# A change to a kernel

A Trainium2 kernel in raw Bass. Each change is traced through the code before it is run; then its result is given, and at the end why.

## The inputs

From the reference program:

~~~python
kernel_name = 'mk_gnn_resnorm_d1_gnn_r64_036fb8'
_drawn_inputs = setup_inputs
def setup_inputs(seed: int=0):
    np.random.seed(seed)
    _w = jnp.asarray
    def _rec_inputs():
        import jax
        import jax.numpy as jnp
        _gk = jax.random.key(seed)
        x = -0.0002117 + 1 * jax.random.normal(jax.random.fold_in(_gk, 1), (50000, 512), jnp.float32)
        _s = jax.random.randint(jax.random.fold_in(_gk, 2), (6250,), 0, 50000, jnp.int32)
        _d = jax.random.randint(jax.random.fold_in(_gk, 3), (6250,), 0, 50000, jnp.int32)
        _loop = jnp.arange(50000, dtype=jnp.int32)
        src = jnp.concatenate([_s, _d, _loop])
        dst = jnp.concatenate([_d, _s, _loop])
        _o = jnp.argsort(dst, stable=True)
        src = src[_o]
        dst = dst[_o]
        return (x, src, dst)
    x, src, dst = _rec_inputs()
    def _L0_gnn_setup():
        import jax, jax.numpy as jnp
        import numpy as np
        N_NODES = 50000
        N_EDGES = 1500000
        D = 512
        LN_EPS = 1e-05
        def _layer_norm(x, gamma, beta):
            mu = jnp.mean(x, axis=-1, keepdims=True)
            var = jnp.mean(jnp.square(x - mu), axis=-1, keepdims=True)
            return (x - mu) * jax.lax.rsqrt(var + LN_EPS) * gamma + beta
        key = jax.random.key(seed)
        ks = jax.random.split(key, 8)
        scale = 1.0 / np.sqrt(D)
        return {'node_feature': jax.random.normal(ks[0], (N_NODES, D), dtype=jnp.float32), 'edge_index': jax.random.randint(ks[1], (2, N_EDGES), 0, N_NODES, dtype=jnp.int32), 'W_l': jax.random.uniform(ks[2], (D, D), jnp.float32, -scale, scale), 'b_l': jnp.zeros((D,), jnp.float32), 'W_r': jax.random.uniform(ks[3], (D, D), jnp.float32, -scale, scale), 'gamma': jnp.ones((D,), jnp.float32), 'beta': jnp.zeros((D,), jnp.float32)}
    _L0_gnn_all = _L0_gnn_setup()
    _L0_gnn_in = {k: v for k, v in _L0_gnn_all.items() if k in ('W_l', 'b_l', 'W_r', 'gamma', 'beta')}
    del _L0_gnn_all
    return {'x': x, 'src': src, 'dst': dst, 'L0_gnn_W_l': _L0_gnn_in['W_l'], 'L0_gnn_b_l': _L0_gnn_in['b_l'], 'L0_gnn_W_r': _L0_gnn_in['W_r'], 'L0_gnn_gamma': _L0_gnn_in['gamma'], 'L0_gnn_beta': _L0_gnn_in['beta']}
def setup_inputs(seed=0):
    import zlib
    import numpy as np
    out = dict(_drawn_inputs(seed))
    spreads = {'L0_gnn_b_l': (0.0, 0.1), 'L0_gnn_gamma': (1.0, 0.2), 'L0_gnn_beta': (0.0, 0.28)}
    factors = {}
    for name, (base, spread) in spreads.items():
        noise = np.random.default_rng([zlib.crc32(name.encode()), seed]).standard_normal(out[name].shape)
        drawn = base * np.exp(spread * noise) if base else spread * noise
        out[name] = jnp.asarray(drawn.astype(out[name].dtype))
    for name, factor in factors.items():
        out[name] = (out[name] * factor).astype(out[name].dtype)
    return out
~~~

## The kernel

This version passes the check below. Parts that the changes do not touch are left out, as marked.

~~~python
import concourse.bass as bass
from concourse import mybir
from contextlib import ExitStack
LANES = 128
PAIR = 2
UNROLL = 6
WINDOW = 128
STRIDE = 120
RUN = WINDOW - STRIDE + 1
FAR = 1 << 20
class Step:
    def __init__(self, at, total, reg=None):
        self.at, self.total, self.reg = at, total, reg
    def plus(self, k):
        return Step(self.at + k, self.total, self.reg)
    def exists(self):
        return self.reg is not None or 0 <= self.at < self.total
    def times(self, m, k):
        if self.reg is None:
            return m * self.at + k
        return self.reg * (m * UNROLL) + (m * self.at + k)
    def slot(self, n):
        return self.at % n
    def turn(self, n, m=1, k=0):
        if self.reg is None:
            return m * (self.at // n) + k
        return self.reg * (m * (UNROLL // n)) + (m * (self.at // n) + k)
def run_steps(eng, total, ahead, behind, body):
    loops = max(total - 1 - ahead - UNROLL, 0) // UNROLL
    for at in range(-ahead, UNROLL):
        body(Step(at, total))
    if loops:
        with eng.Fori(0, loops) as reg:
            for u in range(UNROLL):
                body(Step(UNROLL + u, total, reg))
    for at in range(UNROLL + UNROLL * loops, total + behind):
        body(Step(at, total))
def gnn_kernel(nc, x, src, dst, w_l, b_l, w_r, gamma, beta, out):
    f32, f32r, i32 = mybir.dt.float32, mybir.dt.float32r, mybir.dt.int32
    ALU, ACT, AX = mybir.AluOpType, mybir.ActivationFunctionType, mybir.AxisListType
    N, D = x.shape
    E = src.shape[0]
    KC = D // LANES
    EPS = 1e-5
    GROUP = PAIR * LANES
    NG = -(-N // GROUP)
    P = max(p for p in range(1, LANES + 1) if E % p == 0)
    C = E // P
    MORE = max(E - N, 0)
    NA = max(-(-MORE // (PAIR * STRIDE)), 1)
    ROWS = NA * PAIR * STRIDE + WINDOW
    BODIES = NG // UNROLL
    PER_BODY = -(-C // BODIES)
    QUOTA = [PER_BODY * (u + 1) // UNROLL - PER_BODY * u // UNROLL for u in range(UNROLL)]
    CPAD = PER_BODY * -(-NG // UNROLL)
# ... lines 56 to 63 stand in the diff
        def sb(name, shape, dt=f32):
            return ctx.enter_context(nc.sbuf_tensor(name, shape, dt))
        def sem(name):
            return ctx.enter_context(nc.semaphore(name))
        wl_hi, wl_lo = sb("wl_hi", [LANES, KC, D], f32r), sb("wl_lo", [LANES, KC, D], f32r)
        wr_hi, wr_lo = sb("wr_hi", [LANES, KC, D], f32r), sb("wr_lo", [LANES, KC, D], f32r)
        ws_hi, ws_lo = sb("ws_hi", [LANES, KC, D], f32r), sb("ws_lo", [LANES, KC, D], f32r)
        bias_l, bias_r, bias_s = sb("bias_l", [LANES, D]), sb("bias_r", [LANES, D]), sb("bias_s", [LANES, D])
        ident, ones = sb("ident", [LANES, LANES]), sb("ones", [LANES, LANES])
        eps1, eps4 = sb("eps1", [LANES, 1]), sb("eps4", [LANES, 1])
        X = sb("x_rows", [LANES, UNROLL, PAIR, D])
        G = sb("src_rows", [LANES, 2, PAIR, D])
# ... lines 76 to 105 stand in the diff
        STG = sb("rec_stage", [P, UNROLL, max(QUOTA), 4], i32)
        tail_rec = sb("tail_rec", [1, (ROWS - MORE) * 3], i32)
# ... lines 108 to 114 stand in the diff
        PR = [ctx.enter_context(nc.psum_tensor(f"pR{t}", [LANES, D], f32)) for t in range(PAIR)]
        PZ = [PL, PR]
        s_w, s_edges, s_small = sem("weights_in"), sem("edges_in"), sem("small_in")
        s_pad, s_id0, s_const = sem("edge_pads_set"), sem("ident_zeroed"), sem("constants_set")
        s_wT, s_wdone, s_bias, s_setup = sem("weights_T"), sem("weights_split"), sem("bias_psum"), sem("setup_done")
        s_chain, s_viol, s_flagp, s_flag = sem("dve_setup_chain"), sem("violations"), sem("flag_psum"), sem("flag_set")
        s_passed = sem("waits_passed")
        s_tail, s_pool0 = sem("tail_written"), sem("pool_setup_chain")
# ... lines 123 to 125 left out
        b_bn, b_var, b_sd, b_rs, b_nm = (sem("b_x_" + n) for n in ("bn", "var", "sd", "rs", "nm"))
        b_zn, b_T, b_xt, b_hi, b_lo, b_z = (sem("b_" + n) for n in ("z_rows", "z_T_psum", "z_T", "hi", "lo", "product"))
        b_t, b_y, b_ybn, b_yvar, b_ysd, b_yrs, b_ynm, b_out = (
            sem("b_" + n) for n in ("biased", "y", "y_bn", "y_var", "y_sd", "y_rs", "y_nm", "out"))
        b_stage = sem("b_records_staged")
        b_sc = [sem(f"b_scattered{i}") for i in range(UNROLL)]
# ... lines 132 to 144 stand in the diff
        g_dve, g_act, g_pe = sem("g_dve"), sem("g_act"), sem("g_pe")
        g_in, g_st = sem("g_rows_in"), sem("g_stored")
        block = ctx.enter_context(nc.Block())
        def wide(ap, n):
            return ap.to_broadcast([ap.shape[0], n])
        def node_rows(dram, s):
            if s.reg is None:
                base = min(s.at * GROUP, N - GROUP)
                rows = dram[base:base + GROUP, :]
            else:
                rows = dram[bass.ds(s.times(GROUP, 0), GROUP), :]
            return rows.rearrange("(p t) d -> p t d", t=PAIR)
        def windows(s):
            def one(t):
                if s.reg is None:
                    b = s.at * PAIR * STRIDE + t * STRIDE
                    return dense[b:b + WINDOW, :]
                return dense[bass.ds(s.times(PAIR * STRIDE, t * STRIDE), WINDOW), :]
            return [one(t) for t in range(PAIR)]
        def b_done(eng):
# ... lines 165 to 170 stand in the diff
        def when_fast(eng, fast, general):
            eng.wait_ge(s_flag, 1)
            bad = eng.value_load(flag[0:1, 0:1], min_val=0, max_val=4 * E)
# ... lines 174 to 192 left out
        def _(sp):
# ... lines 194 to 205 left out
            for shifted, k in ((e_next, 1), (e_run, RUN + 1)):
                sp.dma_start(shifted[0:P - 1, :],
                             dst[k:k + (P - 1) * C].rearrange("(p c) -> p c", c=C)).then_inc(s_edges, 16)
                sp.dma_start(shifted[P - 1:P, 0:C - k],
                             dst[k + (P - 1) * C:E].rearrange("(p c) -> p c", p=1)).then_inc(s_edges, 16)
            sp.dma_start(e_prev[1:P, :], dst[C - 1:E - 1].rearrange("(p c) -> p c", c=C)).then_inc(s_edges, 16)
            sp.dma_start(e_prev[0:1, 1:C], dst[0:C - 1].rearrange("(p c) -> p c", p=1)).then_inc(s_edges, 16)
            def b_load(s):
                if s.plus(-UNROLL).exists():
                    sp.wait_ge(b_y, s.plus(-UNROLL).times(PAIR, PAIR))
# ... lines 216 to 221 stand in the diff
            def b_store(s):
                sp.wait_ge(b_out, s.times(PAIR, PAIR))
# ... lines 224 to 229 stand in the diff
                if s.plus(-2).exists():
# ... lines 231 to 254 stand in the diff
                sp.wait_ge(s_setup, 1)
                sp.wait_ge(s_pool0, 2)
                zero = S2[:, :]
# ... lines 258 to 277 left out
        def _(pool):
# ... lines 279 to 285 left out
                               base=0, pattern=[[-1, LANES]], channel_multiplier=1)
            pool.iota(e_no[:, :], pattern=[[1, C]], base=0, channel_multiplier=C)
            pool.iota(IDX[:, 0, 0, 0:1], pattern=[[0, 1]], base=0, channel_multiplier=1).then_inc(s_const, 1)
            pool.memset(tail_rec[:, :], FAR)
            pool.memset(STG[:, :, :, :], 0).then_inc(s_pool0, 1)
# ... lines 291 to 297 stand in the diff
                    pool.wait_ge(b_sc[u], s.turn(UNROLL, 16 * q))
                cols = slice(col, col + q) if s.reg is None else bass.ds(col, q)
                pool.tensor_copy(STG[:, u, 0:q, :], REC[:, cols, :]).then_inc(b_stage, 1)
# ... lines 301 to 306 left out
            def step_b(s):
# ... lines 308 to 310 left out
                if n.exists():
                    for t in range(PAIR):
                        pool.wait_ge(b_hi, n.times(PAIR, t + 1))
                        if s.plus(-1).exists():
                            pool.wait_ge(b_z, s.plus(-1).times(PAIR, t + 1))
                        pool.tensor_tensor(XL[:, n.slot(2), t, :], XT[:, n.slot(2), t, :],
                                           XH[:, n.slot(2), t, :].bitcast(f32), ALU.subtract).then_inc(b_lo, 1)
            def gather(to, rows, idx, done):
# ... lines 319 to 342 stand in the diff
                        pool.indirect_dma_start(
# ... lines 344 to 354 stand in the diff
                    wait_alone(pool, g_ld, k * 32 + 32)
                    gather(G[0:P, 0, 0, :], x[:, :], IDX[0:P, 0, 0, 0:1], g_gat)
                    wait_alone(pool, g_dve, CHUNK_DVE(k, EDGE_DVE))
# ... lines 358 to 363 left out
        def _(dve):
# ... lines 365 to 423 left out
            for full, hi, lo in ((flat(scaled[0]), wl_hi, wl_lo), (flat(scaled[1]), wr_hi, wr_lo),
                                 (flat(G), ws_hi, ws_lo)):
                link(v.tensor_copy(hi[:, :, :], full))
                v.tensor_tensor(lo[:, :, :], full, hi[:, :, :].bitcast(f32), ALU.subtract)
            dve.wait_ge(s_bias, 1)
            v.tensor_scalar(bias_l[:, :], PS[0][:, :], 0.5, None, ALU.mult)
            link(v.tensor_scalar(bias_r[:, :], PL[0][:, :], 0.5, None, ALU.mult))
# ... lines 431 to 443 stand in the diff
            def y_aggr(s, t, bn_done, var_done):
                wait_alone(dve, bn_done, s.times(PAIR, t + 1))
                v.bn_aggr(ys[1][:, s.slot(2), t, :], ys[0][:, s.slot(2), t, :]).then_inc(var_done, 1)
            def step_b(s):
                n, e = s.plus(3), s.plus(-1)
                slot = s.slot(2)
                def total(t):
# ... lines 451 to 462 stand in the diff
                        dve.wait_ge(b_ld[n.slot(UNROLL)], n.turn(UNROLL, 16, 16))
                        if s.plus(1).exists():
                            dve.wait_ge(b_zn, s.plus(1).times(PAIR, PAIR))
                    v.bn_stats(xs[0][:, n.slot(2), t, :], X[:, n.slot(UNROLL), t, :]).then_inc(b_bn, 1)
                if s.exists():
                    total(0)
# ... lines 469 to 474 stand in the diff
                if s.exists():
                    total(1)
                if n.exists():
# ... lines 478 to 492 left out
                if s.exists():
                    y_aggr(s, 0, b_ybn, b_yvar)
                if n.exists():
                    minus_mean(xs, n, b_rs, b_nm)
# ... lines 497 to 584 stand in the diff
                    def then(ins):
                        seen[0] += 1
                        ins.then_inc(g_dve, 1)
                        wait_alone(dve, g_dve, at(seen[0]))
# ... lines 589 to 651 left out
        def _(act):
            a = nc.scalar
            def sqrt(sd, mv, slot, eps, ready, value, done):
                act.wait_ge(ready, value)
                a.activation(sd[:, slot, :], mv[:, slot, :, 1], ACT.Sqrt, bias=eps[:, 0:1]).then_inc(done, 1)
            def normalized(to, rows, st, slot, t):
                return a.activation(to, rows, ACT.Identity, bias=st[4][:, slot, t:t + 1],
                                    scale=st[3][:, slot, t:t + 1])
            def step_b(s):
# ... lines 661 to 671 left out
                if y.exists():
# ... lines 673 to 675 left out
                    for t in range(PAIR):
                        normalized(O[:, y.slot(2), t, :], Y[:, y.slot(2), t, :], ys, y.slot(2), t).then_inc(b_out, 1)
                if e.exists():
                    sqrt(ys[2], ys[1], e.slot(2), eps4, b_yvar, e.times(PAIR, PAIR), b_ysd)
                if n.exists():
                    act.wait_ge(b_nm, n.times(1, 1))
# ... lines 682 to 719 stand in the diff
                    a.activation(gs[2][0:P, 0, 0:1], gs[1][0:P, 0, 0, 1:2], ACT.Sqrt,
                                 bias=eps1[0:P, 0:1]).then_inc(g_act, 1)
                    act.wait_ge(g_dve, CHUNK_DVE(k, 6))
                    a.activation(ZG[0:P, 0, 0, :], G[0:P, 0, 0, :], ACT.Identity, bias=gs[4][0:P, 0, 0:1],
                                 scale=gs[3][0:P, 0, 0:1]).then_inc(g_act, 1)
# ... lines 725 to 741 left out
        def _(pe):
            m_ = nc.tensor
            def chunk(b, k):
                return b[:, k * LANES:(k + 1) * LANES]
            def product(bank, hi, lo, w_hi, w_lo, wait_hi, wait_lo, start=True, stop=True):
# ... lines 747 to 758 left out
            for w, full in enumerate((G, ZG)):
                for k in range(KC):
# ... lines 761 to 763 left out
                    for o in range(KC):
                        last = m_.transpose(chunk(bank, o), chunk(full[:, o // PAIR, o % PAIR, :], k), ident[:, :])
# ... lines 766 to 772 left out
            def transposed(bank, rows):
                for k in range(KC):
                    last = m_.transpose(chunk(bank, k), chunk(rows, k), ident[:, :])
                return last
            def step_b(s):
                n = s.plus(1)
                if n.exists():
                    for t in range(PAIR):
# ... lines 781 to 783 left out
                        transposed(PT[t], ZX[:, n.slot(2), t, :]).then_inc(b_T, 1)
                if s.exists():
                    for t in range(PAIR):
                        if s.plus(-2).exists():
                            pe.wait_ge(b_t, s.plus(-2).times(PAIR, t + 1))
                        product(PZ[s.slot(2)][t][:, :], XH[:, s.slot(2), t, :], XL[:, s.slot(2), t, :], ws_hi, ws_lo,
# ... lines 790 to 800 stand in the diff
                            m_.matmul(chunk(PS[t], k), chunk(ZG[:, m.slot(2), t, :], k),
                                      SEL[:, m.slot(2), t, :], start=True, stop=False)
# ... lines 803 to 828 stand in the diff
                    pe.wait_ge(g_dve, CHUNK_DVE(k, 2))
                    m_.matmul(PT[0][0:P, 0:P], DB[0:P, 0, 0, 0:P], ident[0:P, 0:P],
# ... lines 831 to 866 left out
~~~

## The check

Each version is built for the chip and then run in the instruction-level simulator with its race detector on. The run must end, and the outputs must be finite and agree with the reference within bounds. A version can fail by a data race, a semaphore race, a deadlock, NaN or inf, wrong values, a read of memory that it has not written, or a refusal by the build. The simulator fills memory that was never written with NaN and refuses most reads of bytes that still belong to an earlier tile.

## Change 1, to the kernel above

~~~diff
--- before.py
+++ after.py
@@ -56,8 +56,10 @@
     SUMW = D + 4
     NT = -(-N // LANES)
     SROWS = LANES * -(-(N + LANES) // LANES)
+    STATW = D + 2
+    assert C <= D
     dense = nc.dram_tensor("dense_edges", (ROWS, 3), i32, kind="Internal").ap()
-    sums = nc.dram_tensor("pass_b_sums", (N, D), f32, kind="Internal").ap()
+    sums = nc.dram_tensor("pass_b_sums", (N, STATW), f32, kind="Internal").ap()
     table = nc.dram_tensor("sum_table", (SROWS, SUMW), f32, kind="Internal").ap()
     ctx = ExitStack()
     with ctx:
@@ -76,30 +78,30 @@
         ZX = sb("z_rows", [LANES, 2, PAIR, D])
         ZG = sb("z_src", [LANES, 2, PAIR, D])
         XT = sb("z_T", [LANES, 2, PAIR, D])
-        T = sb("sums", [LANES, 2, PAIR, D])
+        T = sb("sums", [LANES, UNROLL, PAIR, STATW])
         XH, XL = sb("z_T_hi", [LANES, 2, PAIR, D], f32r), sb("z_T_lo", [LANES, 2, PAIR, D], f32r)
         SH, SL = sb("mean_T_hi", [LANES, D], f32r), sb("mean_T_lo", [LANES, D], f32r)
         Y = sb("y_rows", [LANES, 2, PAIR, D])
         O = sb("out_rows", [LANES, 2, PAIR, D])
         SEL = sb("same_dst", [LANES, 2, PAIR, LANES])
         DB = sb("dst_wide", [LANES, 2, PAIR, LANES])
-        def stats(name):
+        def stats(name, slots=2):
+            both = sb(name + "_rs_nm", [LANES, slots, PAIR, 2])
             return (sb(name + "_bn", [LANES, 2, PAIR, 6]), sb(name + "_mv", [LANES, 2, PAIR, 2]),
-                    sb(name + "_sd", [LANES, 2, PAIR]), sb(name + "_rs", [LANES, 2, PAIR]),
-                    sb(name + "_nm", [LANES, 2, PAIR]))
-        xs, gs, ys = stats("xst"), stats("gst"), stats("yst")
+                    sb(name + "_sd", [LANES, 2, PAIR]), both[:, :, :, 0], both[:, :, :, 1], both, slots)
+        xs, gs, ys = stats("xst", UNROLL), stats("gst"), stats("yst")
         IDX = sb("edge_idx", [LANES, UNROLL, PAIR, 3], i32)
         NID = sb("node_idx", [LANES, UNROLL, PAIR], i32)
         DCF = sb("dst_f", [LANES, UNROLL, PAIR])
-        CNT, RC = sb("count", [LANES, UNROLL, PAIR]), sb("rcount", [LANES, UNROLL, PAIR])
+        CNT, RC = sb("count", [LANES, 2, PAIR]), sb("rcount", [LANES, 2, PAIR])
         slot_far = sb("slot_far", [LANES, PAIR])
         lane_no = sb("lane_no", [LANES, 1])
         earlier = sb("earlier", [LANES, LANES])
-        e_d, e_s = sb("e_dst", [P, C], i32), sb("e_src", [P, C], i32)
-        e_next, e_prev = sb("e_next", [P, C], i32), sb("e_prev", [P, C], i32)
-        e_run, e_no = sb("e_run", [P, C], i32), sb("e_no", [P, C], i32)
-        f_a, f_b, f_v = sb("f_a", [P, C]), sb("f_b", [P, C]), sb("f_v", [P, C])
-        f_nl = sb("f_nl", [P, C])
+        def copy_of_list(i):
+            return T[0:P, 2 + i // PAIR, i % PAIR, 0:C]
+        e_d, e_s, e_next = (copy_of_list(i).bitcast(i32) for i in range(3))
+        e_prev, e_run, e_no = (sb(name, [P, C], i32) for name in ("e_prev", "e_run", "e_no"))
+        f_a, f_b, f_v, f_nl = (copy_of_list(i) for i in range(4, 8))
         v_sum = sb("v_sum", [P, 1])
         flag = sb("flag", [1, 1], i32)
         REC = sb("records", [P, CPAD, 4], i32)
@@ -108,7 +110,7 @@
         gcol, bcol = sb("gamma_col", [LANES, KC]), sb("beta_col", [LANES, KC])
         blrow = sb("bl_row", [1, D])
         S2 = sb("sum_rows", [LANES, SUMW])
-        bwide = T[:, 1, :, :].rearrange("p t (k c) -> p (t k) c", c=LANES)
+        bwide = T[:, 1, 0, 0:D].rearrange("p (k c) -> p k c", c=LANES)
         PT = [ctx.enter_context(nc.psum_tensor(f"pT{t}", [LANES, D], f32)) for t in range(PAIR)]
         PS = [ctx.enter_context(nc.psum_tensor(f"pS{t}", [LANES, D], f32)) for t in range(PAIR)]
         PL = [ctx.enter_context(nc.psum_tensor(f"pL{t}", [LANES, D], f32)) for t in range(PAIR)]
@@ -132,13 +134,14 @@
         a_idx = [sem(f"a_idx_in{i}") for i in range(UNROLL)]
         a_gx = [sem(f"a_x_gathered{i}") for i in range(UNROLL)]
         a_gg = [sem(f"a_src_gathered{i}") for i in range(UNROLL)]
-        a_gt = [sem(f"a_sums_gathered{i}") for i in range(2)]
+        a_gt = [sem(f"a_sums_gathered{i}") for i in range(UNROLL)]
         a_st = [sem(f"a_out_scattered{i}") for i in range(2)]
+        b_stat = sem("b_x_stats_kept")
         a_bn, a_var, a_sd, a_rs, a_nm = (sem("a_in_" + n) for n in ("bn", "var", "sd", "rs", "nm"))
         a_prep, a_D, a_sel, a_cnt, a_cnt1, a_rc = (
-            sem("a_" + n) for n in ("dst_ready", "dst_psum", "same_dst", "cnt", "cnt1", "rcount"))
-        a_nx, a_zx, a_zg, a_U, a_hi, a_lo, a_z = (
-            sem("a_" + n) for n in ("in_mean_rs", "z_rows", "z_src", "diff_sum_T", "hi", "lo", "product"))
+            sem("a_" + n) for n in ("dst_ready", "dst_psum", "same_dst", "count_psum", "count", "rcount"))
+        a_zx, a_zg, a_U, a_hi, a_lo, a_z = (
+            sem("a_" + n) for n in ("z_rows", "z_src", "diff_sum_T", "hi", "lo", "product"))
         a_t1, a_y, a_ybn, a_yvar, a_ysd, a_yrs, a_ynm, a_out = (
             sem("a_" + n) for n in ("total", "y", "y_bn", "y_var", "y_sd", "y_rs", "y_nm", "out"))
         g_zero, g_ld, g_gat, g_add = sem("g_zeroed"), sem("g_edges_in"), sem("g_gathered"), sem("g_added")
@@ -165,6 +168,8 @@
             for i in range(2):
                 eng.wait_ge(b_st[i], 16 * len(range(i, NG, 2)))
                 eng.wait_ge(b_ts[i], 16 * len(range(i, NG, 2)))
+        def scatters(i):
+            return PER_BODY * (i // UNROLL) + sum(QUOTA[:i % UNROLL]) < C
         def wait_alone(eng, semaphore, value):
             eng.wait_ge(semaphore, value)
             eng.sem_inc(s_passed, 1)
@@ -216,6 +221,7 @@
                 sp.dma_start(X[:, s.slot(UNROLL), :, :], node_rows(x, s)).then_inc(b_ld[s.slot(UNROLL)], 16)
             def b_store_sums(s):
                 sp.wait_ge(b_t, s.times(PAIR, PAIR))
+                sp.wait_ge(b_stat, s.times(1, 1))
                 if s.at == NG - 1:
                     sp.wait_ge(b_ts[s.plus(-1).slot(2)], s.plus(-1).turn(2, 16, 16))
                 sp.dma_start(node_rows(sums, s), T[:, s.slot(2), :, :]).then_inc(b_ts[s.slot(2)], 16)
@@ -224,6 +230,14 @@
                 if s.at == NG - 1:
                     sp.wait_ge(b_st[s.plus(-1).slot(2)], s.plus(-1).turn(2, 16, 16))
                 sp.dma_start(node_rows(out, s), O[:, s.slot(2), :, :]).then_inc(b_st[s.slot(2)], 16)
+            def a_load(n):
+                old = n.plus(-UNROLL)
+                if old.exists():
+                    sp.wait_ge(a_prep, old.times(1, 1))
+                    for done in (a_gx, a_gg, a_gt):
+                        wait_alone(sp, done[n.slot(UNROLL)], n.turn(UNROLL, 16 * PAIR))
+                for t, rows in enumerate(windows(n)):
+                    sp.dma_start(IDX[:, n.slot(UNROLL), t, :], rows).then_inc(a_idx[n.slot(UNROLL)], 16)
             def step_b(s):
                 if s.plus(5).exists():
                     b_load(s.plus(5))
@@ -231,24 +245,22 @@
                     b_store(s.plus(-2))
                 if s.exists():
                     b_store_sums(s)
+                if s.at == NG - 2 and s.reg is None:
+                    sp.wait_ge(s_tail, 16)
+                    for u in range(UNROLL):
+                        sp.wait_ge(b_sc[u], 16 * QUOTA[u] * len([i for i in range(u, NG, UNROLL) if scatters(i)]))
+                    for n in range(min(5, NA)):
+                        a_load(Step(n, NA))
             def step_a(s):
-                n = s.plus(4)
-                if n.exists():
-                    old = n.plus(-UNROLL)
-                    if old.exists():
-                        wait_alone(sp, a_gt[old.slot(2)], old.turn(2, 16 * PAIR, 16 * PAIR))
-                    for t, rows in enumerate(windows(n)):
-                        sp.dma_start(IDX[:, n.slot(UNROLL), t, :], rows).then_inc(a_idx[n.slot(UNROLL)], 16)
+                n = s.plus(5)
+                if n.exists() and (s.reg is not None or s.at >= 0):
+                    a_load(n)
             def fast():
                 sp.wait_ge(s_pool0, 2)
                 sp.dma_start(dense[MORE:ROWS, :].rearrange("(a r) c -> a (r c)", a=1),
                              tail_rec[0:1, :]).then_inc(s_tail, 16)
                 run_steps(sp, NG, 5, 2, step_b)
-                b_done(sp)
-                sp.wait_ge(s_tail, 16)
-                for u in range(UNROLL):
-                    sp.wait_ge(b_sc[u], 16 * QUOTA[u] * len(range(u, NG, UNROLL)))
-                run_steps(sp, NA, 4, 1, step_a)
+                run_steps(sp, NA, 5, 2, step_a)
                 for i in range(2):
                     sp.wait_ge(a_st[i], 16 * PAIR * len(range(i, NA, 2)))
             def general():
@@ -291,7 +303,7 @@
             pool.memset(S2[:, :], 0.0).then_inc(s_pool0, 1)
             def b_scatter(s):
                 q, u = QUOTA[s.slot(UNROLL)], s.slot(UNROLL)
-                if not q:
+                if not q or s.reg is None and not scatters(s.at):
                     return
                 col = s.turn(UNROLL, PER_BODY, sum(QUOTA[:u]))
                 if s.plus(-UNROLL).exists():
@@ -319,24 +331,31 @@
                 pool.indirect_dma_start(out=to, out_offset=None, in_=rows,
                                         in_offset=bass.IndirectOffsetOnAxis(ap=idx, axis=0),
                                         bounds_check=N - 1, oob_is_err=False).then_inc(done, 16)
+            def gather_rows(n):
+                q = n.slot(UNROLL)
+                pool.wait_ge(a_idx[q], n.turn(UNROLL, 16 * PAIR, 16 * PAIR))
+                if n.plus(-UNROLL).exists():
+                    wait_alone(pool, a_y, n.plus(-UNROLL).times(PAIR, PAIR))
+                for t in range(PAIR):
+                    gather(X[:, q, t, :], x[:, :], IDX[:, q, t, 1:2], a_gx[q])
+            def gather_sources(n):
+                q = n.slot(UNROLL)
+                if n.plus(-2).exists():
+                    wait_alone(pool, a_zg, n.plus(-2).times(PAIR, PAIR))
+                for t in range(PAIR):
+                    gather(G[:, n.slot(2), t, :], x[:, :], IDX[:, q, t, 0:1], a_gg[q])
+            def gather_sums(n):
+                q = n.slot(UNROLL)
+                if n.plus(-UNROLL).exists():
+                    wait_alone(pool, a_t1, n.plus(-UNROLL).times(PAIR, PAIR))
+                for t in range(PAIR):
+                    gather(T[:, q, t, :], sums[:, :], IDX[:, q, t, 1:2], a_gt[q])
+            EARLY = min(2, NA)
             def step_a(s):
-                n = s.plus(3)
-                if n.exists():
-                    pool.wait_ge(a_idx[n.slot(UNROLL)], n.turn(UNROLL, 16 * PAIR, 16 * PAIR))
-                    if n.plus(-UNROLL).exists():
-                        pool.wait_ge(a_y, n.plus(-UNROLL).times(PAIR, PAIR))
-                    if s.plus(1).exists() and (s.reg is not None or s.at >= -1):
-                        wait_alone(pool, a_zg, s.plus(1).times(PAIR, PAIR))
-                    for t in range(PAIR):
-                        gather(G[:, n.slot(2), t, :], x[:, :], IDX[:, n.slot(UNROLL), t, 0:1], a_gg[n.slot(UNROLL)])
-                        gather(X[:, n.slot(UNROLL), t, :], x[:, :], IDX[:, n.slot(UNROLL), t, 1:2], a_gx[n.slot(UNROLL)])
-                m = s.plus(1)
-                if m.exists():
-                    if s.plus(-1).exists():
-                        wait_alone(pool, a_t1, s.plus(-1).times(PAIR, PAIR))
-                    for t in range(PAIR):
-                        gather(T[:, m.slot(2), t, :], sums[:, :], IDX[:, m.slot(UNROLL), t, 1:2], a_gt[m.slot(2)])
-                y = s.plus(-1)
+                n, y = s.plus(4), s.plus(-2)
+                if n.exists() and (s.reg is not None or n.at >= EARLY):
+                    gather_rows(n)
+                    gather_sums(n)
                 if y.exists():
                     for t in range(PAIR):
                         wait_alone(pool, a_out, y.times(PAIR, t + 1))
@@ -344,11 +363,21 @@
                             out=out[:, :], out_offset=bass.IndirectOffsetOnAxis(ap=NID[:, y.slot(UNROLL), t:t + 1], axis=0),
                             in_=O[:, y.slot(2), t, :], in_offset=None,
                             bounds_check=N - 1, oob_is_err=False).then_inc(a_st[y.slot(2)], 16)
+                if n.exists() and (s.reg is not None or n.at >= EARLY):
+                    gather_sources(n)
             def fast():
                 pool.wait_ge(s_setup, 1)
                 run_steps(pool, NG, 5, 2, step_b)
+                for n in range(EARLY):
+                    wait_alone(pool, a_idx[n], 16 * PAIR)
+                    gather_sources(Step(n, NA))
+                wait_alone(pool, b_y, NG * PAIR)
+                for n in range(EARLY):
+                    gather_rows(Step(n, NA))
                 b_done(pool)
-                run_steps(pool, NA, 4, 1, step_a)
+                for n in range(EARLY):
+                    gather_sums(Step(n, NA))
+                run_steps(pool, NA, 5, 2, step_a)
             def general():
                 pool.wait_ge(s_setup, 1)
                 with pool.Fori(0, C) as k:
@@ -431,13 +460,13 @@
             v.memset(SEL[:, :, :, :], 0.0)
             link(v.memset(G[:, :, :, :], 0.0))
             v.tensor_tensor(bias_s[:, :], bias_l[:, :], bias_r[:, :], ALU.add).then_inc(s_setup, 1)
-            def reciprocal(st, s, sd_ready, done, per=1, n=0):
-                wait_alone(dve, sd_ready, s.times(per, n + 1))
-                return v.reciprocal(st[3][:, s.slot(2), :], st[2][:, s.slot(2), :]).then_inc(done, 1)
-            def minus_mean(st, s, rs_done, done, per=1, n=0, sign=1):
-                dve.wait_ge(rs_done, s.times(per, n + 1))
-                v.scalar_tensor_tensor(out=st[4][:, s.slot(2), :], in0=st[1][:, s.slot(2), :, 0], scalar=float(-sign),
-                                       in1=st[3][:, s.slot(2), :], op0=ALU.mult, op1=ALU.mult).then_inc(done, 1)
+            def reciprocal(st, s, sd_ready, done):
+                wait_alone(dve, sd_ready, s.times(1, 1))
+                return v.reciprocal(st[3][:, s.slot(st[6]), :], st[2][:, s.slot(2), :]).then_inc(done, 1)
+            def minus_mean(st, s, rs_done, done):
+                dve.wait_ge(rs_done, s.times(1, 1))
+                v.scalar_tensor_tensor(out=st[4][:, s.slot(st[6]), :], in0=st[1][:, s.slot(2), :, 0], scalar=-1.0,
+                                       in1=st[3][:, s.slot(st[6]), :], op0=ALU.mult, op1=ALU.mult).then_inc(done, 1)
             def y_stats(s, t, y_done, bn_done):
                 dve.wait_ge(y_done, s.times(PAIR, t + 1))
                 v.bn_stats(ys[0][:, s.slot(2), t, :], Y[:, s.slot(2), t, :]).then_inc(bn_done, 1)
@@ -451,12 +480,12 @@
                     dve.wait_ge(b_z, s.times(PAIR, t + 1))
                     if s.plus(-2).exists() and t == 0:
                         dve.wait_ge(b_ts[slot], s.turn(2, 16))
-                    v.tensor_tensor(T[:, slot, t, :], PZ[slot][t][:, :], bias_s[:, :], ALU.add).then_inc(b_t, 1)
+                    v.tensor_tensor(T[:, slot, t, 0:D], PZ[slot][t][:, :], bias_s[:, :], ALU.add).then_inc(b_t, 1)
                 def rectified(t):
                     if s.plus(-2).exists():
                         dve.wait_ge(b_out, s.plus(-2).times(PAIR, t + 1))
                     dve.wait_ge(b_t, s.times(PAIR, t + 1))
-                    v.scalar_tensor_tensor(out=Y[:, slot, t, :], in0=T[:, slot, t, :], scalar=0.0,
+                    v.scalar_tensor_tensor(out=Y[:, slot, t, :], in0=T[:, slot, t, 0:D], scalar=0.0,
                                            in1=X[:, s.slot(UNROLL), t, :], op0=ALU.max, op1=ALU.add).then_inc(b_y, 1)
                 def x_stats(t):
                     if t == 0:
@@ -469,6 +498,8 @@
                 if e.exists():
                     reciprocal(ys, e, b_ysd, b_yrs)
                 if s.exists():
+                    v.tensor_scalar(T[:, slot, :, D:STATW], xs[5][:, s.slot(UNROLL), :, :], -1.0, None,
+                                    ALU.mult).then_inc(b_stat, 1)
                     rectified(0)
                 if e.exists():
                     minus_mean(ys, e, b_yrs, b_ynm)
@@ -497,88 +528,106 @@
                 if s.exists():
                     y_aggr(s, 1, b_ybn, b_yvar)
             def step_a(s):
-                n = s.plus(2)
-                if n.exists():
-                    q = n.slot(UNROLL)
-                    dve.wait_ge(a_gx[q], n.turn(UNROLL, 16 * PAIR, 16 * PAIR))
-                    dve.wait_ge(a_gg[q], n.turn(UNROLL, 16 * PAIR, 16 * PAIR))
+                e, m, n, g = s.plus(-1), s.plus(1), s.plus(2), s.plus(3)
+                slot, q = s.slot(2), s.slot(UNROLL)
+                def total(t):
+                    if t == 0:
+                        dve.wait_ge(a_gt[q], s.turn(UNROLL, 16 * PAIR, 16 * PAIR))
+                        dve.wait_ge(a_rc, s.times(1, 1))
+                    dve.wait_ge(a_z, s.times(PAIR, t + 1))
+                    if s.plus(-2).exists():
+                        dve.wait_ge(a_out, s.plus(-2).times(PAIR, t + 1))
+                    v.scalar_tensor_tensor(out=Y[:, slot, t, :], in0=PZ[slot][t][:, :], scalar=RC[:, slot, t:t + 1],
+                                           in1=T[:, q, t, 0:D], op0=ALU.mult, op1=ALU.add).then_inc(a_t1, 1)
+                def rectified(t):
+                    dve.wait_ge(a_t1, s.times(PAIR, t + 1))
+                    v.scalar_tensor_tensor(out=Y[:, slot, t, :], in0=Y[:, slot, t, :], scalar=0.0,
+                                           in1=X[:, q, t, :], op0=ALU.max, op1=ALU.add).then_inc(a_y, 1)
+                def same_dst(t):
                     if s.exists():
-                        dve.wait_ge(a_zg, s.times(PAIR, PAIR))
-                    for t in range(PAIR):
-                        v.bn_stats(xs[0][:, n.slot(2), t, :], X[:, q, t, :])
-                        v.bn_stats(gs[0][:, n.slot(2), t, :], G[:, n.slot(2), t, :]).then_inc(a_bn, 1)
-                    for t in range(PAIR):
-                        wait_alone(dve, a_bn, n.times(PAIR, t + 1))
-                        v.bn_aggr(xs[1][:, n.slot(2), t, :], xs[0][:, n.slot(2), t, :])
-                        v.bn_aggr(gs[1][:, n.slot(2), t, :], gs[0][:, n.slot(2), t, :]).then_inc(a_var, 1)
-                    if s.exists():
-                        dve.wait_ge(a_D, s.times(PAIR, PAIR))
-                    old = n.plus(-UNROLL)
+                        dve.wait_ge(a_cnt, s.times(1, 1))
+                    dve.wait_ge(a_D, n.times(PAIR, t + 1))
+                    v.tensor_scalar(SEL[:, n.slot(2), t, :], PT[t][:, 0:LANES], DCF[:, n.slot(UNROLL), t:t + 1],
+                                    None, ALU.is_equal).then_inc(a_sel, 1)
+                def low_part(t):
+                    dve.wait_ge(a_hi, m.times(PAIR, t + 1))
+                    if e.exists():
+                        dve.wait_ge(a_z, e.times(PAIR, t + 1))
+                    v.tensor_tensor(XL[:, m.slot(2), t, :], PS[t][:, :], XH[:, m.slot(2), t, :].bitcast(f32),
+                                    ALU.subtract).then_inc(a_lo, 1)
+                def source_stats(t):
+                    if t == 0:
+                        dve.wait_ge(a_gg[g.slot(UNROLL)], g.turn(UNROLL, 16 * PAIR, 16 * PAIR))
+                        if m.exists():
+                            dve.wait_ge(a_zg, m.times(PAIR, PAIR))
+                    v.bn_stats(gs[0][:, g.slot(2), t, :], G[:, g.slot(2), t, :]).then_inc(a_bn, 1)
+                def source_aggr(t):
+                    wait_alone(dve, a_bn, g.times(PAIR, t + 1))
+                    v.bn_aggr(gs[1][:, g.slot(2), t, :], gs[0][:, g.slot(2), t, :]).then_inc(a_var, 1)
+                if s.exists():
+                    total(0)
+                if e.exists():
+                    reciprocal(ys, e, a_ysd, a_yrs)
+                if n.exists():
+                    reciprocal(gs, n, a_sd, a_rs)
+                if s.exists():
+                    rectified(0)
+                if e.exists():
+                    minus_mean(ys, e, a_yrs, a_ynm)
+                if n.exists():
+                    minus_mean(gs, n, a_rs, a_nm)
+                    same_dst(0)
+                if m.exists():
+                    low_part(0)
+                if s.exists():
+                    total(1)
+                if n.exists():
+                    same_dst(1)
+                if m.exists():
+                    low_part(1)
+                if s.exists():
+                    rectified(1)
+                if m.exists():
+                    dve.wait_ge(a_cnt, m.times(1, 1))
+                    for t in range(PAIR):
+                        count = v.tensor_scalar(CNT[:, m.slot(2), t:t + 1], PT[t][:, LANES:LANES + 1], 1.0, None,
+                                                ALU.add)
+                    count.then_inc(a_cnt1, 1)
+                if g.exists():
+                    source_stats(0)
+                if m.exists():
+                    dve.wait_ge(a_cnt1, m.times(1, 1))
+                    v.reciprocal(RC[:, m.slot(2), :], CNT[:, m.slot(2), :]).then_inc(a_rc, 1)
+                if s.exists():
+                    y_stats(s, 0, a_y, a_ybn)
+                if g.exists():
+                    source_stats(1)
+                    source_aggr(0)
+                if s.exists():
+                    y_stats(s, 1, a_y, a_ybn)
+                if g.exists():
+                    source_aggr(1)
+                if s.exists():
+                    y_aggr(s, 0, a_ybn, a_yvar)
+                if g.exists():
+                    if m.exists():
+                        dve.wait_ge(a_D, m.times(PAIR, PAIR))
+                    old = g.plus(-UNROLL)
                     if old.exists():
                         dve.wait_ge(a_st[old.slot(2)], old.turn(2, 16 * PAIR, 16 * PAIR))
-                    for t in range(PAIR):
-                        v.tensor_copy(DB[:, n.slot(2), t, :], wide(IDX[:, q, t, 1:2], LANES))
-                    v.tensor_copy(DCF[:, q, :], IDX[:, q, :, 1])
-                    v.tensor_tensor(NID[:, q, :], IDX[:, q, :, 2], slot_far[:, :], ALU.add).then_inc(a_prep, 1)
-                e = s.plus(-1)
-                if e.exists():
-                    reciprocal(ys, e, a_ysd, a_yrs)
-                if n.exists():
-                    reciprocal(xs, n, a_sd, a_rs, 2, 0)
-                    reciprocal(gs, n, a_sd, a_rs, 2, 1)
-                if e.exists():
-                    minus_mean(ys, e, a_yrs, a_ynm)
-                if n.exists():
-                    minus_mean(xs, n, a_rs, a_nx, 2, 0, -1)
-                    minus_mean(gs, n, a_rs, a_nx, 2, 1)
-                    dve.wait_ge(a_nx, n.times(2, 2))
-                    v.tensor_scalar(xs[3][:, n.slot(2), :], xs[3][:, n.slot(2), :], -1.0, None,
-                                    ALU.mult).then_inc(a_nm, 1)
-                m = s.plus(1)
-                if m.exists():
-                    for t in range(PAIR):
-                        dve.wait_ge(a_hi, m.times(PAIR, t + 1))
-                        if s.plus(-1).exists():
-                            dve.wait_ge(a_z, s.plus(-1).times(PAIR, t + 1))
-                        v.tensor_tensor(XL[:, m.slot(2), t, :], PS[t][:, :], XH[:, m.slot(2), t, :].bitcast(f32),
-                                        ALU.subtract).then_inc(a_lo, 1)
-                if n.exists():
-                    if s.exists():
-                        dve.wait_ge(a_U, s.times(PAIR, PAIR))
-                    for r in range(PAIR):
-                        dve.wait_ge(a_D, n.times(PAIR, r + 1))
-                        v.tensor_scalar(SEL[:, n.slot(2), r, :], PT[r][:, 0:LANES], DCF[:, n.slot(UNROLL), r:r + 1],
-                                        None, ALU.is_equal).then_inc(a_sel, 1)
-                    dve.wait_ge(a_sel, n.times(PAIR, PAIR))
-                    v.reduce_sum(CNT[:, n.slot(UNROLL), :], SEL[:, n.slot(2), :, :], AX.X).then_inc(a_cnt, 1)
-                for t in range(PAIR):
-                    if s.exists():
-                        y = Y[:, s.slot(2), t, :]
-                        dve.wait_ge(a_gt[s.slot(2)], s.turn(2, 16 * PAIR, 16 * PAIR))
-                        dve.wait_ge(a_z, s.times(PAIR, t + 1))
-                        if s.plus(-2).exists():
-                            dve.wait_ge(a_out, s.plus(-2).times(PAIR, t + 1))
-                        v.scalar_tensor_tensor(out=y, in0=PZ[s.slot(2)][t][:, :], scalar=RC[:, s.slot(UNROLL), t:t + 1],
-                                               in1=T[:, s.slot(2), t, :], op0=ALU.mult, op1=ALU.add).then_inc(a_t1, 1)
-                    if t == 0 and n.exists():
-                        dve.wait_ge(a_cnt, n.times(1, 1))
-                        v.tensor_scalar(CNT[:, n.slot(UNROLL), :], CNT[:, n.slot(UNROLL), :], 1.0, None,
-                                        ALU.add).then_inc(a_cnt1, 1)
-                    if s.exists():
-                        dve.wait_ge(a_t1, s.times(PAIR, t + 1))
-                        v.scalar_tensor_tensor(out=y, in0=y, scalar=0.0, in1=X[:, s.slot(UNROLL), t, :],
-                                               op0=ALU.max, op1=ALU.add).then_inc(a_y, 1)
-                        y_stats(s, t, a_y, a_ybn)
-                    if t == 0 and n.exists():
-                        dve.wait_ge(a_cnt1, n.times(1, 1))
-                        v.reciprocal(RC[:, n.slot(UNROLL), :], CNT[:, n.slot(UNROLL), :]).then_inc(a_rc, 1)
-                if s.exists():
-                    for t in range(PAIR):
-                        y_aggr(s, t, a_ybn, a_yvar)
+                    r = g.slot(UNROLL)
+                    dve.wait_ge(a_idx[r], g.turn(UNROLL, 16 * PAIR, 16 * PAIR))
+                    v.tensor_copy(DB[:, g.slot(2), 0, :], wide(IDX[:, r, 0, 1:2], LANES))
+                if s.exists():
+                    y_aggr(s, 1, a_ybn, a_yvar)
+                if g.exists():
+                    v.tensor_copy(DB[:, g.slot(2), 1, :], wide(IDX[:, r, 1, 1:2], LANES))
+                    v.tensor_copy(DCF[:, r, :], IDX[:, r, :, 1])
+                    v.tensor_tensor(NID[:, r, :], IDX[:, r, :, 2], slot_far[:, :], ALU.add).then_inc(a_prep, 1)
             def fast():
                 run_steps(dve, NG, 5, 2, step_b)
-                b_done(dve)
-                run_steps(dve, NA, 4, 1, step_a)
+                dve.wait_ge(b_out, NG * PAIR)
+                run_steps(dve, NA, 5, 2, step_a)
             def general():
                 def count(at):
                     seen = [0]
@@ -682,38 +731,44 @@
                     if s.exists():
                         act.wait_ge(b_T, s.times(PAIR, PAIR))
                     for t in range(PAIR):
-                        normalized(ZX[:, n.slot(2), t, :], X[:, n.slot(UNROLL), t, :], xs, n.slot(2), t).then_inc(b_zn, 1)
+                        normalized(ZX[:, n.slot(2), t, :], X[:, n.slot(UNROLL), t, :], xs, n.slot(UNROLL),
+                                   t).then_inc(b_zn, 1)
             def step_a(s):
-                m = s.plus(1)
+                y, e, m, n = s.plus(-2), s.plus(-1), s.plus(1), s.plus(2)
+                if e.exists():
+                    sqrt(ys[2], ys[1], e.slot(2), eps4, a_yvar, e.times(PAIR, PAIR), a_ysd)
+                if n.exists():
+                    sqrt(gs[2], gs[1], n.slot(2), eps1, a_var, n.times(PAIR, PAIR), a_sd)
                 if m.exists():
                     for t in range(PAIR):
                         act.wait_ge(a_U, m.times(PAIR, t + 1))
-                        if s.plus(-1).exists():
-                            act.wait_ge(a_z, s.plus(-1).times(PAIR, t + 1))
+                        if e.exists():
+                            act.wait_ge(a_z, e.times(PAIR, t + 1))
                         a.activation(XH[:, m.slot(2), t, :], PS[t][:, :], ACT.Identity).then_inc(a_hi, 1)
-                y = s.plus(-1)
                 if y.exists():
-                    sqrt(ys[2], ys[1], y.slot(2), eps4, a_yvar, y.times(PAIR, PAIR), a_ysd)
-                n = s.plus(2)
-                if n.exists():
-                    sqrt(xs[2], xs[1], n.slot(2), eps1, a_var, n.times(PAIR, PAIR), a_sd)
-                    sqrt(gs[2], gs[1], n.slot(2), eps1, a_var, n.times(PAIR, PAIR), a_sd)
-                    act.wait_ge(a_nm, n.times(1, 1))
+                    act.wait_ge(a_ynm, y.times(1, 1))
+                    if y.plus(-2).exists():
+                        act.wait_ge(a_st[y.slot(2)], y.turn(2, 16 * PAIR))
+                    elif y.at == 0:
+                        b_done(act)
+                    for t in range(PAIR):
+                        normalized(O[:, y.slot(2), t, :], Y[:, y.slot(2), t, :], ys, y.slot(2), t).then_inc(a_out, 1)
+                if n.exists():
+                    q = n.slot(UNROLL)
                     if s.exists():
                         act.wait_ge(a_U, s.times(PAIR, PAIR))
-                    for t in range(PAIR):
-                        normalized(ZX[:, n.slot(2), t, :], X[:, n.slot(UNROLL), t, :], xs, n.slot(2), t).then_inc(a_zx, 1)
+                    act.wait_ge(a_nm, n.times(1, 1))
+                    for t in range(PAIR):
                         normalized(ZG[:, n.slot(2), t, :], G[:, n.slot(2), t, :], gs, n.slot(2), t).then_inc(a_zg, 1)
-                if y.exists():
-                    act.wait_ge(a_ynm, y.times(1, 1))
-                    if s.plus(-3).exists():
-                        act.wait_ge(a_st[y.slot(2)], y.turn(2, 16 * PAIR))
-                    for t in range(PAIR):
-                        normalized(O[:, y.slot(2), t, :], Y[:, y.slot(2), t, :], ys, y.slot(2), t).then_inc(a_out, 1)
+                    act.wait_ge(a_gx[q], n.turn(UNROLL, 16 * PAIR, 16 * PAIR))
+                    act.wait_ge(a_gt[q], n.turn(UNROLL, 16 * PAIR, 16 * PAIR))
+                    for t in range(PAIR):
+                        a.activation(ZX[:, n.slot(2), t, :], X[:, q, t, :], ACT.Identity, bias=T[:, q, t, D + 1:D + 2],
+                                     scale=T[:, q, t, D:D + 1]).then_inc(a_zx, 1)
             def fast():
                 run_steps(act, NG, 5, 2, step_b)
-                b_done(act)
-                run_steps(act, NA, 4, 1, step_a)
+                act.wait_ge(b_z, NG * PAIR)
+                run_steps(act, NA, 5, 2, step_a)
             def general():
                 with act.Fori(0, C) as k:
                     act.wait_ge(g_dve, CHUNK_DVE(k, 4))
@@ -790,11 +845,12 @@
                                 lambda: pe.wait_ge(b_hi, s.times(PAIR, t + 1)),
                                 lambda: pe.wait_ge(b_lo, s.times(PAIR, t + 1))).then_inc(b_z, 1)
             def step_a(s):
-                m = s.plus(1)
-                if m.exists():
-                    for t in range(PAIR):
+                m, g = s.plus(1), s.plus(3)
+                for t in range(PAIR):
+                    if m.exists():
                         pe.wait_ge(a_sel, m.times(PAIR, t + 1))
                         pe.wait_ge(a_zg, m.times(PAIR, t + 1))
+                        pe.wait_ge(a_zx, m.times(PAIR, t + 1))
                         if s.exists():
                             pe.wait_ge(a_lo, s.times(PAIR, t + 1))
                         for k in range(KC):
@@ -803,26 +859,32 @@
                             last = m_.matmul(chunk(PS[t], k), chunk(ZX[:, m.slot(2), t, :], k),
                                              SEL[:, m.slot(2), t, :], start=False, stop=True)
                         last.then_inc(a_U, 1)
-                n = s.plus(2)
-                if n.exists():
-                    pe.wait_ge(a_prep, n.times(1, 1))
-                    for r in range(PAIR):
-                        if m.exists():
-                            pe.wait_ge(a_sel, m.times(PAIR, r + 1))
-                        m_.matmul(PT[r][:, 0:LANES], DB[:, n.slot(2), r, :], ident[:, :],
-                                  start=True, stop=True).then_inc(a_D, 1)
-                for t in range(PAIR):
                     if s.exists():
                         if s.plus(-2).exists():
                             pe.wait_ge(a_t1, s.plus(-2).times(PAIR, t + 1))
                         product(PZ[s.slot(2)][t][:, :], XH[:, s.slot(2), t, :], XL[:, s.slot(2), t, :], wl_hi, wl_lo,
                                 lambda: pe.wait_ge(a_hi, s.times(PAIR, t + 1)),
                                 lambda: pe.wait_ge(a_lo, s.times(PAIR, t + 1))).then_inc(a_z, 1)
+                if m.exists():
+                    if s.exists():
+                        pe.wait_ge(a_cnt1, s.times(1, 1))
+                    for t in range(PAIR):
+                        last = m_.matmul(PT[t][:, LANES:LANES + 1], SEL[:, m.slot(2), t, :], ones[:, 0:1],
+                                         start=True, stop=True)
+                    last.then_inc(a_cnt, 1)
+                if g.exists():
+                    pe.wait_ge(a_prep, g.times(1, 1))
+                    for t in range(PAIR):
+                        if s.plus(2).exists():
+                            pe.wait_ge(a_sel, s.plus(2).times(PAIR, t + 1))
+                        m_.matmul(PT[t][:, 0:LANES], DB[:, g.slot(2), t, :], ident[:, :],
+                                  start=True, stop=True).then_inc(a_D, 1)
             def fast():
                 pe.wait_ge(s_setup, 1)
                 run_steps(pe, NG, 5, 2, step_b)
-                b_done(pe)
-                run_steps(pe, NA, 4, 1, step_a)
+                pe.wait_ge(b_hi, NG * PAIR)
+                pe.wait_ge(b_t, NG * PAIR)
+                run_steps(pe, NA, 5, 2, step_a)
             def general():
                 pe.wait_ge(s_setup, 1)
                 with pe.Fori(0, C) as k:
~~~

### Trace

1. The diff, hunk by hunk.
   - Header: `sums` grows to (N, 514).
   - Tiles: `T` becomes [128, 6, 2, 514]. Seven setup lists become views of `T` slots 2 to 5. `rs`/`nm` become views of one tile, with six slots for `xs`. `CNT`/`RC` drop to two slots. `bwide` shrinks.
   - Semaphores: `a_gt` goes from 2 to 6, `b_stat` is new, `a_nx` goes, `a_cnt` becomes "count_psum".
   - SP: `scatters`, `a_load`, early loads at step NG-2, pass A `ahead` 5.
   - Pool: split gathers, `EARLY` prologue, `b_scatter` stops early.
   - DVE: statistics columns in pass B, pass A rewritten.
   - ACT: `ZX` from the stored statistics, new order.
   - PE: the count is a matmul into `PT[t]` column 128, and `D` runs three steps ahead.

2. Constants. N=50000, E=62500, D=512 give NG=196, P=125, C=500, MORE=12500, NA=53, ROWS=12848, PER_BODY=16, QUOTA=[2,3,3,2,3,3] and CPAD=528. Pass B runs 30 loop trips (steps 6 to 185) and then a tail from 186. Pass A has (53-1-5-6)//6 = 6 trips, steps 6 to 41, and a tail of 42 to 54.

3. Space. `T` goes from 8192 to 24672 bytes per partition, and seven lists of 2000 bytes leave. Growth is about 2.5 KB. The listed tiles add to roughly 204 KB (about 199 KiB) against about 208 KiB usable, so there is room.

4. Do the list views collide with `T`? `copy_of_list(i)` for i up to 7 lies in slots 2 to 5, while `bwide` is in slot 1. Pass B writes only slots 0 and 1. Slots 2 to 5 are first gathered into by the pool after `b_done(pool)`, which follows DVE's setup through `b_t`. The setup lines that use `bwide` are left out, but it holds the KC=4 chunks of one [D] row.

5. Stale rows under FAR indices. Only step 52 sees FAR rows (window starts 12480 and 12600). Its `T` slot 4 was fully gathered at n=4, 10, ..., 46. The stale rows are therefore finite and their outputs are dropped, so no NaN arises there.

6. Scatters. `scatters(186)`: 496 < 500; `scatters(187)`: 498; `scatters(188)`: 501, false. SP's counts are 32 for u=0 and u=1, and 31 for the rest. This matches the pool's cut, with all register steps below 186 scattering. Column 500 is a pad. SP's early loads at step 194 wait only on `s_tail` and `b_sc`, neither of which needs SP's later steps.

7. Statistics in pass B. `T[:, slot, :, D:STATW]` takes `xs[5]` times -1, that is -rs and mean*rs, so pass A's `ZX` is the negated normalized row. `total(0)` has waited `b_ts` and `b_z`, and `b_z` lies behind ACT's `b_nm` wait, so the same-engine read is ordered by a semaphore. `b_store_sums` waits `b_stat` at `s.times(1, 1)`. Closed.

8. Pool in pass A. `gather_rows(6)` waits `a_y` ≥ 2 for step 0, and `gather_sums(6)` waits `a_t1` ≥ 2. ACT also reads `T[:, q, t, D:D+1]`, but `a_t1` follows `a_z`, `a_U` and `a_zx`, so that read is over. `gather_sources(2)` waits `a_zg` for step 0. `a_load(6)` waits `a_prep` ≥ 1 and 32 on each of the three gather semaphores. `a_idx` is met by single turns, since the reload follows all its readers.

9. Deadlock in a middle step s. DVE `total(0)` needs PE's `a_z(s)`, which needs `a_lo(s)` from DVE step s-1. `same_dst` needs `a_D(s+2)` from PE step s-1 and `a_cnt(s)` from PE step s-1. ACT's `a_out(s-2)` needs `a_ynm(s-2)` from DVE step s-1 and `a_U(s+1)` from PE step s. PE's `a_prep(s+3)` comes at the end of DVE step s, after nothing that PE step s still owes. No cycle.

10. `PS`, `PZ`, `XH`, `XL`. `a_U(m)` waits `a_lo(s)`, which follows `a_hi`. The product waits `a_t1(s-2)`. Writes of `XH` and `XL` wait `a_z(e)`. The pass boundary uses `b_z`, `b_out`, `b_hi` and `b_t` at 392. These close.

11. `PT[t]` now has two users on PE. The `D` matmul writes `PT[t][:, 0:LANES]`, and the count writes `PT[t][:, LANES:LANES + 1]`. Both fall in one 2 KiB bank ([128, 512] f32 fills one). DVE reads the first range in `same_dst` and the second for `CNT`. Is every PE write ordered against every DVE read of that bank?
   - `D(g=s+3)` waits `a_prep(g)`, which is after DVE's `CNT` read, and `a_sel(s+2)`. Ordered.
   - `CNT` reads wait `a_cnt(m)`. Ordered.
   - The count of m=s+1 is preceded on PE in step s by waits on `a_sel(s+1)`, `a_zg(s+1)`, `a_zx(s+1)`, `a_lo(s)`, `a_hi(s)`, `a_t1(s-2)` and `a_cnt1(s)`.

12. The last item, with numbers for s=10. PE at the end of step 9 wrote `D(12)` into `PT[0]` and `PT[1]`. DVE reads them in step 10: `same_dst(0)`, and `same_dst(1)` after `total(1)`, waiting only on `a_cnt(10)` (`a_cnt` ≥ 11) and `a_D(12)`. PE in step 10 runs its two `a_U` groups and two products, then `pe.wait_ge(a_cnt1, 11)`, already met in DVE step 9, and issues the count of 11 into both banks. `a_sel(11)` also belongs to DVE step 9. Nothing PE waits for comes from `same_dst` of 12, and `same_dst` does not wait for `a_cnt(11)`.

13. Could another wait stand in? DVE's `total(1)` waits `a_z(10, 2)`, the PE instruction immediately before the count. That releases `same_dst(1)`, a read of `PT[1]`, at about the moment PE writes `PT[0]` and `PT[1]` column 128. ACT's waits that PE passes through (`a_zx(11)`) date from ACT step 9. So the read and the write stay unordered. The bytes are disjoint, but the Trainium skill's PSUM page says a TensorE write and a VectorE read in one bank and quadrant collide even at disjoint columns, and that guarding must be by bank. This pair recurs in every step with both `m` and `n`.

14. Weighing. Space, scatter counts, pool gathers, the stored statistics and the pass boundary all close. The open place is the count matmul into `PT[t]` against `same_dst` reading the same bank, with no ordering wait on either side and close timing in every pass A step with both `m` and `n`. The forecast is a data race by PSUM bank conflict. The remaining doubt is whether the detector objects to disjoint columns of one bank.

Verdict before the run: it fails with a data race (chance of passing: 30 in 100).

### Result

The version failed with a data race.

~~~text
PsumBankConflict: PSUM bank conflict (core 0): PE WRITE(pT0) and the earlier DVE READ(pT0) both use PSUM bank 0, partitions 0-31, and nothing orders them: the earlier instruction is DVE instruction #3419 and engine PE is only synchronized with DVE instructions through #3416.
Prior Instruction I-3179 : DVE TensorScalarPtr wait:S[a_dst_psum]>=3 out=[dt.float32@same_dst_set+256:[[512, 128], [1, 128]]] in=[dt.float32@pT0_set:[[512, 128], [1, 128]], dt.float32@dst_f_set+2:[[12, 128], [1, 1]]] op0=AluOpType.is_equal reverse0=False op1=AluOpType.bypass reverse1=False apply_transpose=False is_tensor_scalar_addr=False is_scalar_tensor_tensor=False is_tensor_tensor_scan=False negate_second_output=False  update:S[a_same_dst]++1
Current Instruction I-7221 :  PE Matmult out=[dt.float32@pT0_set+128:[[512, 128], [1, 1]]] in=[dt.float32@ones_set:[[128, 128], [1, 1]], dt.float32@same_dst_set:[[512, 128], [1, 128]]] start_tensor_calc=True stop_tensor_calc=True tile_size=(128, 128) tile_position=(0, 0) 
~~~

## Trying a fix

Step 12 found this. The PE matmul writing pT0+128 is the count of edge step 0; the DVE is_equal waiting a_dst_psum>=3 is same_dst(0) of edge step 1. Before each count, PE must wait for that tile's a_sel of s.plus(2); the present wait follows both counts.

~~~diff
--- before.py
+++ after.py
@@ -870,4 +870,6 @@
                         pe.wait_ge(a_cnt1, s.times(1, 1))
                     for t in range(PAIR):
+                        if s.plus(2).exists():
+                            pe.wait_ge(a_sel, s.plus(2).times(PAIR, t + 1))
                         last = m_.matmul(PT[t][:, LANES:LANES + 1], SEL[:, m.slot(2), t, :], ones[:, 0:1],
                                          start=True, stop=True)
~~~

Each count now follows the DVE read of its bank. Deadlock is the new risk: before same_dst(1), DVE needs a_z(s), a_hi(m), a_out(s-2) and the previous count, all obtainable from PE work before the new wait; it needs a_cnt(m) only afterwards. The last steps are guarded by exists(). The D write already waits for a_prep and thus the CNT reads. A hidden later fault in pass A is the main doubt. Chance of passing: 84 in 100.

The patched version passed the check.

The patched version passed in the simulator, though it was not run on a chip. It cures the fault: each count waits for the DVE read of its own bank, and the pass bears out that the new wait brings no deadlock. It gives up the freedom of the count to run beside that read. The later `a_sel` wait before the `D` matmul repeats the new one wherever `m` exists. Where `m` does not, the `a_prep` wait in front of it already covers the same reads, since DVE issues both `same_dst` reads of a step before the instruction that raises `a_prep`. No other place needs mending.

## Why change 1 failed

The bank decides, not the columns: the Trainium skill's PSUM page has a TensorE write and a VectorE read collide within one bank and quadrant. Before the change the count was `v.reduce_sum` over `SEL` in SBUF, and the one PE write into `PT[r]` in pass A waited for `a_sel` of the previous step.

By that page a chip would be harmed whenever the two overlap: PSUM_COLLISION and wrong reads, even at disjoint columns. Whether they overlap in time here is not run.

The trace in hindsight. The forecast was right. Steps 11 to 13 decided it, and they hold: they list PE's waits before the count, find none from `same_dst` of the later step, and apply the bank rule. The worked trip was s=10; the checker met the same pair already at s=-1, where PE skips even `a_cnt1`. Step 4's order through DVE's setup and its `bwide` reading rest on left-out lines; the build's acceptance settles step 3's space. The first run settles step 14's doubt: the detector does object to disjoint columns of one bank. It stopped before the stale `T` rows of step 5; the patched version ran to the end with finite outputs, in line with that step.

To carry over. When a change gives a PSUM tile a second TensorE writer in other columns, check every read or write of that bank by another engine against the new write, starting at the prologue steps where conditional waits are skipped.
